# A change to a kernel

A Trainium2 kernel in Tile for eight cores. Each change is traced through the code before it is run; then its result is given, and at the end why.

## The inputs

From the reference program:

~~~python
kernel_name = 'mk_sandwich_d1_jaxref_r4_e0faea'
~~~

The reference program's inputs, by name, type and shape, before any split over the cores:

~~~text
L0_attn_x: bfloat16 [2, 4096, 256]
L0_attn_pos_phases: bfloat16 [4096, 256]
L0_attn_Wpv: bfloat16 [256, 256]
L0_attn_bpv: bfloat16 [256]
L0_attn_Wk: bfloat16 [256, 256]
L0_attn_bk: bfloat16 [256]
L0_attn_Wkv: bfloat16 [256, 256]
L0_attn_bkv: bfloat16 [256]
L0_attn_Wg1: bfloat16 [512, 256]
L0_attn_bg1: bfloat16 [256]
L0_attn_Wg2: bfloat16 [256, 1]
L0_attn_bg2: bfloat16 [1]
L0_attn_Wb1: bfloat16 [256, 128]
L0_attn_bb1: bfloat16 [128]
L0_attn_Wb2: bfloat16 [128, 2]
L0_attn_bb2: bfloat16 [2]
L0_attn_ln_g: bfloat16 [256]
L0_attn_ln_b: bfloat16 [256]
L0_attn_Wo: bfloat16 [256, 256]
L0_attn_bo: bfloat16 [256]
L0_ffn_Wq: bfloat16 [256, 512]
L0_ffn_bq: bfloat16 [512]
L0_ffn_K1: bfloat16 [64, 32]
L0_ffn_K2: bfloat16 [64, 32]
L0_ffn_W_up: bfloat16 [16384, 256]
L0_ffn_W_down: bfloat16 [16384, 256]
~~~

## The kernel

This version passes the check below.

~~~python
from contextlib import ExitStack
import numpy as np
import concourse.bass as bass
from concourse import mybir
F32 = mybir.dt.float32
BF = mybir.dt.bfloat16
I32 = mybir.dt.int32
A = mybir.AluOpType
AF = mybir.ActivationFunctionType
E = mybir.EngineType
PI = float(np.pi)
EPS = 1e-5
NT = 8
CT = 2
NCH = NT // CT
TC = CT * 128
NH = CT * 8
SIG = 19.0
BELL = 2 / np.sqrt(np.pi)
ONE = 1.125
LSH = 10
LPL = 8
MAGIC = 12582912.0
SPI = 3.1415925
def input_shard_spec():
    return {"L0_attn_pos_phases": (("core_b", "hbm"), None)}
def kernel(tc, ins, outs):
    nc = tc.nc
    V, S, G, T = nc.vector, nc.scalar, nc.gpsimd, nc.tensor
    out = outs[0][:, :, :].rearrange("b l d -> (b l) d")
    xf = ins["L0_attn_x"][:, :, :].rearrange("b l d -> (b l) d")
    g = lambda n: ins["L0_attn_" + n]
    f = lambda n: ins["L0_ffn_" + n]
    mask = np.zeros((8, 128), np.float32)
    for p in range(8):
        for r in range(8):
            if r < p and r // 4 == p // 4:
                mask[p, 64 + r] = 1.0
                mask[p, 96 + r] = 1.0
    mask_d = nc.inline_tensor(mask, name="carry_mask")
    with ExitStack() as ctx:
        cp = ctx.enter_context(tc.sbuf_pool(name="const", bufs=1))
        pp = ctx.enter_context(tc.psum_pool(name="ps", bufs=2))
        fa = ctx.enter_context(tc.sbuf_pool(name="ffa", bufs=1))
        att_cm = tc.sbuf_pool(name="att", bufs=1)
        ap = att_cm.__enter__()
        ctx.enter_context(tc.manual_schedule(engines={E.Activation, E.DVE, E.PE, E.Pool}))
        def ptile(tag, dt=F32):
            w = {"one": 512, "hold": 512, "big": 1024}[tag]
            return pp.tile([128, w * (2 if dt == BF else 1)], dt, name="ps_" + tag + ("b" if dt == BF else ""), tag=tag, bufs=2)
        def wload(pool, name, src, k, n, eng):
            t = pool.tile([128, k, n], BF, name=name)
            eng.dma_start(out=t[:], in_=src[:, :].rearrange("(k p) n -> p k n", p=128))
            return t
        pid = nc.sync.partition_id()
        pp_in = ap.tile([128, NT, 256], BF, name="pp_in")
        S.dma_start(out=pp_in[:], in_=g("pos_phases")[:, :].rearrange("(i p) d -> p i d", p=128))
        wg1 = wload(ap, "wg1", g("Wg1"), 4, 256, S)
        xnt = ap.tile([128, 2, (NT + 1) * 128], BF, name="xnt")
        ght = ap.tile([128, 2, 1024], BF, name="ght")
        bht = ap.tile([128, 1024], BF, name="bht")
        wa = ap.tile([128, 2, 512], BF, name="wa")
        wb1 = ap.tile([128, 2, 128], BF, name="wb1")
        wkv = ap.tile([128, 2, 256], BF, name="wkv")
        PH = lambda n, dt, b: ap.tile([128, 2, 256], dt, name=n, bufs=b)
        rr = [PH("rr", F32, 4) for _ in range(4)]
        ab = [PH("ab", F32, 4) for _ in range(4)]
        x = ap.tile([128, NT + 1, 256], BF, name="x")
        V.memset(x[:, NT, :], 0.0)
        for h in range(2):
            nc.sync.dma_start(out=x[:, 4 * h:4 * h + 4, :], in_=xf[bass.ds(pid * 1024 + 512 * h, 512), :].rearrange("(i p) d -> p i d", p=128))
        nc.sync.dma_start(out=x[0:1, NT, :], in_=xf[bass.ds(((pid + 1) % 8) * 1024, 1), :])
        nc.sync.dma_start(out=x[1:2, NT, :], in_=xf[bass.ds((pid // 4) * 4096, 1), :])
        bcols = cp.tile([128, 16], BF, name="bcols")
        nc.sync.dma_start(out=bcols[:, 0:2], in_=g("bg1")[:].rearrange("(m p) -> p m", p=128))
        nc.sync.dma_start(out=wa[:, :, 256:512], in_=g("Wk")[:, :].rearrange("(k p) n -> p k n", p=128))
        nc.sync.dma_start(out=wa[:, :, 0:256], in_=g("Wpv")[:, :].rearrange("(k p) n -> p k n", p=128))
        nc.sync.dma_start(out=wkv[:], in_=g("Wkv")[:, :].rearrange("(k p) n -> p k n", p=128))
        nc.sync.dma_start(out=wb1[:], in_=g("Wb1")[:, :].rearrange("(k p) n -> p k n", p=128))
        nc.sync.dma_start(out=bcols[:, 2:3], in_=g("bb1")[:].rearrange("(m p) -> p m", p=128))
        wg2 = wload(ap, "wg2", g("Wg2"), 2, 1, nc.sync)
        nc.sync.dma_start(out=bcols[:, 11:12], in_=g("bg2")[:].unsqueeze(0).to_broadcast([128, 1]))
        wb2 = wload(ap, "wb2", g("Wb2"), 1, 2, nc.sync)
        nc.sync.dma_start(out=bcols[:, 12:14], in_=g("bb2")[:].unsqueeze(0).to_broadcast([128, 2]))
        brow = ap.tile([128, 768], BF, name="brow")
        for j, n in enumerate(("bpv", "bk", "bkv")):
            S.dma_start(out=brow[:, j * 256:(j + 1) * 256], in_=g(n)[:].unsqueeze(0).to_broadcast([128, 256]))
        mcol = ap.tile([128, 1], F32, name="mcol")
        nc.sync.dma_start(out=mcol[:], in_=mask_d[bass.ds(pid, 1), :].rearrange("o p -> p o"))
        wo_in = wload(ap, "wo_in", g("Wo"), 2, 256, nc.sync)
        nc.sync.dma_start(out=bcols[:, 7:9], in_=g("ln_g")[:].rearrange("(m p) -> p m", p=128))
        nc.sync.dma_start(out=bcols[:, 9:11], in_=g("ln_b")[:].rearrange("(m p) -> p m", p=128))
        borow = ap.tile([1, 256], BF, name="borow")
        nc.sync.dma_start(out=borow[:], in_=g("bo")[:].unsqueeze(0))
        wq = wload(cp, "wq", f("Wq"), 2, 512, nc.sync)
        nc.sync.dma_start(out=bcols[:, 3:7], in_=f("bq")[:].rearrange("(m p) -> p m", p=128))
        kk = ap.tile([128, 32], BF, name="kk")
        nc.sync.dma_start(out=kk[0:64, :], in_=f("K1")[:, :])
        nc.sync.dma_start(out=kk[64:128, :], in_=f("K2")[:, :])
        wd = ap.tile([128, 32, 256], BF, name="wd")
        nc.sync.dma_start(out=wd[:], in_=f("W_down")[0:4096, :].rearrange("(p l) d -> p l d", l=32))
        S.preload_act_table_set("sqrt_and_others")
        idn = cp.tile([128, 128], BF, name="idn")
        idf = cp.tile([128, 128], F32, name="idf")
        G.memset(idf[:], 0.0)
        G.affine_select(out=idf[:], in_=idf[:], compare_op=A.not_equal, fill=1.0, base=0, pattern=[[-1, 128]], channel_multiplier=1)
        ones = ap.tile([128, 128], BF, name="ones")
        V.memset(ones[:], 1.0)
        epsc = cp.tile([128, 1], F32, name="epsc")
        V.memset(epsc[:], EPS)
        V.tensor_copy(out=idn[:], in_=idf[:])
        tri_i = ap.tile([128, 128], BF, name="tri_i")
        tri_s = ap.tile([128, 128], BF, name="tri_s")
        G.affine_select(out=tri_i[:], in_=ones[:], compare_op=A.is_ge, fill=0.0, base=0, pattern=[[1, 128]], channel_multiplier=-1)
        G.affine_select(out=tri_s[:], in_=ones[:], compare_op=A.is_gt, fill=0.0, base=0, pattern=[[1, 128]], channel_multiplier=-1)
        iota = cp.tile([128, 64], I32, name="iota")
        G.iota(iota[:], pattern=[[-1, 64]], base=63, channel_multiplier=0)
        srow = ap.tile([128, 1040], BF, name="srow")
        G.memset(srow[:], 0.0)
        kb = cp.tile([128, 256], BF, name="kb")
        G.memset(kb[:], 0.0)
        ind = ap.tile([128, NT, 9], BF, name="ind")
        V.memset(ind[:], 0.0)
        for j in range(NT):
            V.memset(ind[:, j, j + 1:9], 1.0)
        neghalf = cp.tile([128, 16], F32, name="neghalf")
        V.memset(neghalf[:], -0.5)
        halfpi = cp.tile([128, 1], F32, name="halfpi")
        V.memset(halfpi[:], PI / 2)
        bc = cp.tile([128, 16], F32, name="bc")
        x1 = cp.tile([128, NT, 256], F32, name="x1")
        c3 = cp.tile([128, NT], F32, name="c3")
        xn4t = cp.tile([128, 2, NT * 128], BF, name="xn4t")
        wdt = cp.tile([128, 2, 32, 128], BF, name="wdt")
        def stats(pool, srcs, tag, bufs=2):
            n = len(srcs)
            st = pool.tile([128, n, 6], F32, name="st" + tag, bufs=bufs)
            mv = pool.tile([128, n, 2], F32, name="mv" + tag, bufs=bufs)
            for i, s in enumerate(srcs):
                V.bn_stats(out=st[:, i, :], in_=s)
                V.bn_aggr(out=mv[:, i, :], in_=st[:, i, :])
            return mv
        def rstd(pool, mv, n, tag, bufs=2):
            rs = pool.tile([128, n], F32, name="rs" + tag, bufs=bufs)
            S.activation(out=rs[:], in_=mv[:, :, 1], func=AF.Sqrt, bias=epsc[:])
            V.reciprocal(out=rs[:], in_=rs[:])
            return rs
        mm = T.matmul
        xna = ap.tile([128, NT + 1, 256], BF, name="xna")
        warm = ap.tile([128, 512], BF, name="warm")
        V.memset(warm[:], 0.0)
        def keep_warm(n):
            pw = ptile("big")
            for _ in range(n):
                mm(pw[:, 0:512], ones[:], warm[:], start=True, stop=True)
        keep_warm(30)
        def norm1(grp):
            mv1 = stats(ap, [x[:, i, :] for i in grp], "1" + str(grp[0]), 1)
            rs1 = rstd(ap, mv1, len(grp), "1" + str(grp[0]), 1)
            for n, i in enumerate(grp):
                V.tensor_scalar(out=xna[:, i, :], in0=x[:, i, :], scalar1=mv1[:, n, 0:1], scalar2=rs1[:, n:n + 1], op0=A.subtract, op1=A.mult)
                pt = ptile("one", BF)
                for k in range(2):
                    T.transpose(pt[:, k * 128:(k + 1) * 128], xna[:, i, k * 128:(k + 1) * 128], idn[:])
                S.copy(out=xnt[:, :, i * 128:(i + 1) * 128], in_=pt[:, 0:256].rearrange("p (k t) -> p k t", k=2))
        norm1(range(0, 4))
        norm1(range(4, NT + 1))
        S.preload_act_table_set("gelu_and_others")
        V.tensor_copy(out=bc[:, 0:3], in_=bcols[:, 0:3])
        for c in range(4):
            ppc = pp_in[:, 2 * c:2 * c + 2, :]
            G.tensor_scalar(out=ab[c][:], in0=ppc, scalar1=1.0 / (2 * PI), scalar2=MAGIC, op0=A.mult, op1=A.add)
            G.tensor_scalar(out=ab[c][:], in0=ab[c][:], scalar1=1.0, scalar2=-MAGIC, op0=A.mult, op1=A.add)
            V.scalar_tensor_tensor(out=rr[c][:], in0=ab[c][:], scalar=-2.0 * PI, in1=ppc, op0=A.mult, op1=A.add)
            V.tensor_scalar(out=ab[c][:].bitcast(I32), in0=rr[c][:].bitcast(I32), scalar1=0x7fffffff, scalar2=None, op0=A.bitwise_and)
        gh0 = ap.tile([128, 2, 1], BF, name="gh0")
        for c in range(2):
            for m in range(2):
                pg = ptile(("one", "hold")[c])
                for k in range(4):
                    mm(pg[:], wg1[:, k, m * 128:(m + 1) * 128], xnt[:, k % 2, c * 512 + 1 - k // 2:c * 512 + 513 - k // 2], start=(k == 0), stop=(k == 3))
                S.activation(out=ght[:, m, c * 512:(c + 1) * 512], in_=pg[:], func=AF.Gelu, bias=bc[:, m:m + 1])
        p0 = ptile("one")
        for m in range(2):
            for k in range(2):
                mm(p0[:, m:m + 1], wg1[:, k, m * 128:(m + 1) * 128], xnt[:, k, 1025:1026], start=(k == 0), stop=(k == 1))
        for m in range(2):
            S.activation(out=gh0[:, m, :], in_=p0[:, m:m + 1], func=AF.Gelu, bias=bc[:, m:m + 1])
        for c in range(2):
            pb = ptile(("one", "hold")[c])
            for k in range(2):
                mm(pb[:], wb1[:, k, :], xnt[:, k, c * 512:(c + 1) * 512], start=(k == 0), stop=(k == 1))
            S.activation(out=bht[:, c * 512:(c + 1) * 512], in_=pb[:], func=AF.Gelu, bias=bc[:, 2:3])
        plg = ptile("one")
        for i in range(NT):
            for m in range(2):
                mm(plg[:, i:i + 1], ght[:, m, i * 128:(i + 1) * 128], wg2[:, m, :], start=(m == 0), stop=(m == 1))
        for m in range(2):
            mm(plg[:, 8:9], gh0[:, m, :].to_broadcast([128, 128]), wg2[:, m, :], start=(m == 0), stop=(m == 1))
        V.tensor_scalar(out=bc[:, 11:14], in0=bcols[:, 11:14], scalar1=0.5, scalar2=None, op0=A.mult)
        V.tensor_tensor(out=bc[:, 14:15], in0=bc[:, 13:14], in1=bc[:, 12:13], op=A.subtract)
        gt = ap.tile([128, 9], F32, name="gt")
        S.preload_act_table_set("silu_and_others")
        S.activation(out=gt[:], in_=plg[:, 0:9], func=AF.Tanh, bias=bc[:, 11:12], scale=0.5)
        gate = ap.tile([128, 9], F32, name="gate")
        V.tensor_scalar(out=gate[:], in0=gt[:], scalar1=0.5, scalar2=0.5, op0=A.mult, op1=A.add)
        gateb = ap.tile([128, 8], BF, name="gateb")
        V.tensor_copy(out=gateb[:], in_=gate[:, 0:8])
        plb = ptile("one")
        for i in range(NT):
            mm(plb[:, 2 * i:2 * i + 2], bht[:, i * 128:(i + 1) * 128], wb2[:, 0, :], start=True, stop=True)
        lb = ap.tile([128, NT, 2], F32, name="lb")
        ld = ap.tile([128, NT], F32, name="ld")
        a1 = ap.tile([128, NT], F32, name="a1")
        a2 = ap.tile([128, NT], F32, name="a2")
        tr = ap.tile([128, NT, 4, 256], BF, name="tr")
        xq = ap.tile([128, NT, 4, 256], BF, name="xq")
        hold = {}
        pf = []
        def values(p):
            th, tab, pvv, kvv = PH("th", F32, 2), PH("tab", F32, 2), PH("pvv", BF, 2), PH("kvv", BF, 2)
            hold[p] = th, tab, pvv, kvv
            for u in range(2):
                i = 2 * p + u
                pa = ptile("big")
                for k in range(2):
                    mm(pa[:, 0:512], xnt[:, k, i * 128:(i + 1) * 128], wa[:, k, :], start=(k == 0), stop=False)
                mm(pa[:, 0:512], idn[:], brow[:, 0:512], start=False, stop=True)
                for k in range(2):
                    mm(pa[:, 512:768], xnt[:, k, i * 128 + 1:i * 128 + 129], wkv[:, k, :], start=(k == 0), stop=False)
                mm(pa[:, 512:768], idn[:], brow[:, 512:768], start=False, stop=True)
                S.activation(out=th[:, u, :], in_=pa[:, 256:512], func=AF.Tanh)
                S.copy(out=pvv[:, u, :], in_=pa[:, 0:256])
                V.tensor_scalar(out=kvv[:, u, :], in0=pa[:, 512:768], scalar1=gate[:, i:i + 1], scalar2=None, op0=A.mult)
            V.tensor_scalar(out=tab[:].bitcast(I32), in0=th[:].bitcast(I32), scalar1=0x7fffffff, scalar2=None, op0=A.bitwise_and)
            cs = slice(2 * p, 2 * p + 2)
            S.activation(out=tr[:, cs, 1, :], in_=rr[p][:], func=AF.Sin, scale=1.0 - 1e-6)
            S.activation(out=tr[:, cs, 0, :], in_=ab[p][:], func=AF.Sin, scale=-1.0, bias=halfpi[:])
        def products(p):
            th, tab, pvv, kvv = hold.pop(p)
            cs = slice(2 * p, 2 * p + 2)
            S.activation(out=tr[:, cs, 3, :], in_=th[:], func=AF.Sin, scale=SPI)
            S.activation(out=tr[:, cs, 2, :], in_=tab[:], func=AF.Sin, scale=-SPI, bias=halfpi[:])
            for q, v in enumerate((pvv, kvv)):
                for u in range(2):
                    i = 2 * p + u
                    V.tensor_tensor(out=xq[:, i, 2 * q:2 * q + 2, :], in0=tr[:, i, 2 * q:2 * q + 2, :], in1=v[:, u, :].unsqueeze(1).to_broadcast([128, 2, 256]), op=A.mult)
        def prefix(p):
            if p == 0:
                pf.extend((ptile("hold"), ptile("hold"), ptile("one")))
            for j in (2 * p, 2 * p + 1):
                for h in range(2):
                    mm(pf[h][0:9, :], ind[:, j, :], xq[:, j, 2 * h:2 * h + 2, :].rearrange("p a d -> p (a d)"), start=(j == 0), stop=(j == NT - 1))
                mm(pf[2][0:9, 0:1], ind[:, j, :], gateb[:, j:j + 1], start=(j == 0), stop=(j == NT - 1))
        values(0)
        for p in range(1, 4):
            values(p)
            products(p - 1)
            if p == 1:
                V.tensor_copy(out=lb[:], in_=plb[:, 0:16].rearrange("p (i c) -> p i c", c=2))
                V.tensor_tensor(out=ld[:], in0=lb[:, :, 1], in1=lb[:, :, 0], op=A.subtract)
                S.activation(out=ld[:], in_=ld[:], func=AF.Tanh, bias=bc[:, 14:15], scale=0.5)
            if p > 1:
                prefix(p - 2)
        products(3)
        prefix(2)
        prefix(3)
        S.copy(out=srow[0:9, 1024:1025], in_=pf[2][0:9, 0:1])
        for h in range(2):
            S.copy(out=srow[0:9, h * 512:(h + 1) * 512], in_=pf[h][0:9, :])
        V.tensor_tensor(out=srow[32:41, 1024:1025], in0=pf[2][0:9, 0:1], in1=srow[0:9, 1024:1025], op=A.subtract)
        for h in range(2):
            V.tensor_tensor(out=srow[32:41, h * 512:(h + 1) * 512], in0=pf[h][0:9, :], in1=srow[0:9, h * 512:(h + 1) * 512], op=A.subtract)
        with tc.collective(replica_groups=[list(range(8))], shared_outs=[srow[64:72, :], srow[96:104, :]], sems=1) as cc:
            n = cc.remote_dma_broadcast_einops(srow[64:72, :], srow[8:9, :], remote_sem=cc.sems[0], repeat="R p f -> S (R p) f")
            n += cc.remote_dma_broadcast_einops(srow[96:104, :], srow[40:41, :], remote_sem=cc.sems[0], repeat="R p f -> S (R p) f")
            cc.wait_inc(cc.sems[0], n, acquire=[srow[64:72, :], srow[96:104, :]])
        S.preload_act_table_set("sqrt_and_others")
        def wd_transpose(n):
            k, l0 = n // 4, n % 4 * 8
            pt = ptile("big", BF)
            for l in range(8):
                T.transpose(pt[:, l * 128:(l + 1) * 128], wd[:, l0 + l, k * 128:(k + 1) * 128], idn[:])
            S.copy(out=wdt[:, k, l0:l0 + 8, :], in_=pt[:, 0:1024].rearrange("p (l e) -> p l e", l=8))
        V.tensor_scalar(out=a1[:], in0=ld[:], scalar1=-0.5 / 16, scalar2=0.5 / 16, op0=A.mult, op1=A.add)
        V.tensor_scalar(out=a2[:], in0=ld[:], scalar1=0.5 / 16, scalar2=0.5 / 16, op0=A.mult, op1=A.add)
        selc = ap.tile([128, NT], F32, name="selc")
        V.tensor_tensor(out=selc[:], in0=idf[:, 0:8], in1=idf[:, 32:40], op=A.add)
        V.tensor_scalar(out=selc[:], in0=selc[:], scalar1=mcol[:], scalar2=None, op0=A.add)
        sel = ap.tile([128, NT, 128], BF, name="sel")
        V.tensor_copy(out=sel[:], in_=selc[:].unsqueeze(2).to_broadcast([128, NT, 128]))
        dgs = ap.tile([128, NT, 2, 128], BF, name="dgs")
        for i in range(NT):
            V.tensor_scalar(out=dgs[:, i, 0, :], in0=idn[:], scalar1=a1[:, i:i + 1], scalar2=None, op0=A.mult)
        V.tensor_copy(out=bc[:, 3:11], in_=bcols[:, 3:11])
        wo = ap.tile([128, 2, 256], BF, name="wo")
        for k in range(2):
            V.tensor_scalar(out=wo[:, k, :], in0=wo_in[:, k, :], scalar1=bc[:, 7 + k:8 + k], scalar2=None, op0=A.mult)
        crow = ap.tile([128, 256], BF, name="crow")
        G.memset(crow[:], 0.0)
        pr = ptile("one")
        for k in range(2):
            mm(pr[0:1, 0:256], bcols[:, 9 + k:10 + k], wo_in[:, k, :], start=(k == 0), stop=False)
        mm(pr[0:1, 0:256], ones[0:1, 0:1], borow[:], start=False, stop=True)
        S.copy(out=crow[0:1, :], in_=pr[0:1, 0:256])
        for n in range(4):
            wd_transpose(n)
        ktp = ptile("one", BF)
        T.transpose(ktp[0:32, 0:128], kk[:], idn[:])
        for q in range(4):
            V.tensor_copy(out=kb[q * 32:(q + 1) * 32, q * 64:(q + 1) * 64], in_=ktp[0:32, (q % 2) * 64:(q % 2) * 64 + 64])
        pgc = ptile("one")
        for i in range(NT):
            mm(pgc[:, i:i + 1], tri_s[:], gateb[:, i:i + 1], start=True, stop=False)
            mm(pgc[:, i:i + 1], sel[0:104, i, :], srow[0:104, 1024:1025], start=False, stop=True)
        gc = ap.tile([128, NT], F32, name="gc")
        V.tensor_scalar(out=gc[:], in0=pgc[:, 0:8], scalar1=gate[:, 8:9], scalar2=1.0, op0=A.add, op1=A.max)
        S.activation(out=gc[:], in_=gc[:], func=AF.Sqrt)
        V.reciprocal(out=gc[:], in_=gc[:])
        V.tensor_tensor(out=a2[:], in0=a2[:], in1=gc[:], op=A.mult)
        for i in range(NT):
            V.tensor_scalar(out=dgs[:, i, 1, :], in0=idn[:], scalar1=a2[:, i:i + 1], scalar2=None, op0=A.mult)
        W = {}
        def pcm(i):
            if i >= NT:
                return
            W["pc", i] = pc = ptile("big")
            for h in range(2):
                mm(pc[:, h * 512:(h + 1) * 512], (tri_i, tri_s)[h][:], xq[:, i, 2 * h:2 * h + 2, :].rearrange("p a d -> p (a d)"), start=True, stop=False)
            for h in range(2):
                mm(pc[:, h * 512:(h + 1) * 512], sel[0:104, i, :], srow[0:104, h * 512:(h + 1) * 512], start=False, stop=True)
        def blend(i):
            g_, u = i // 2, i % 2
            pc = W.pop(("pc", i))
            if u == 0:
                W["pbl", g_] = ptile("one")
            pbl = W["pbl", g_]
            pr_ = ap.tile([128, 4, 256], BF, name="prod", bufs=2)
            V.tensor_tensor(out=pr_[:], in0=pc[:].rearrange("p (a d) -> p a d", a=4), in1=tr[:, i, :, :], op=A.mult)
            for a in range(4):
                mm(pbl[:, u * 256:(u + 1) * 256], dgs[:, i, a // 2, :], pr_[:, a, :], start=(a == 0), stop=(a == 3))
        def root(mv, tag):
            rs = ap.tile([128, 2], F32, name="rs" + tag, bufs=3)
            S.activation(out=rs[:], in_=mv[:, :, 1], func=AF.Sqrt, bias=epsc[:])
            return rs
        def ln2a(g_):
            pbl = W["pbl", g_]
            W["mv2", g_] = mv2 = stats(ap, [pbl[:, u * 256:(u + 1) * 256] for u in range(2)], "2", 3)
            W["rs2", g_] = root(mv2, "2")
        def ln2b(g_):
            pbl, mv2, rs2 = W.pop(("pbl", g_)), W["mv2", g_], W["rs2", g_]
            V.reciprocal(out=rs2[:], in_=rs2[:])
            nm = ap.tile([128, 2], F32, name="nm2", bufs=3)
            V.scalar_tensor_tensor(out=nm[:], in0=mv2[:, :, 0], scalar=-1.0, in1=rs2[:], op0=A.mult, op1=A.mult)
            z = ap.tile([128, 2, 256], BF, name="z", bufs=2)
            for u in range(2):
                S.activation(out=z[:, u, :], in_=pbl[:, u * 256:(u + 1) * 256], func=AF.Identity, scale=rs2[:, u:u + 1], bias=nm[:, u:u + 1])
            pt = ptile("one", BF)
            for u in range(2):
                for k in range(2):
                    T.transpose(pt[:, (2 * k + u) * 128:(2 * k + u + 1) * 128], z[:, u, k * 128:(k + 1) * 128], idn[:])
            zt = ap.tile([128, 2, 256], BF, name="zt", bufs=2)
            S.copy(out=zt[:], in_=pt[:, 0:512].rearrange("p (k t) -> p k t", k=2))
            W["po", g_] = po = ptile("hold")
            for u in range(2):
                o = po[:, u * 256:(u + 1) * 256]
                mm(o, ones[:], crow[:], start=True, stop=False)
                mm(o, idn[:], xna[:, 2 * g_ + u, :], start=False, stop=False)
                for k in range(2):
                    mm(o, zt[:, k, u * 128:(u + 1) * 128], wo[:, k, :], start=False, stop=(k == 1))
        def ln3a(g_):
            po = W["po", g_]
            W["mv3", g_] = mv3 = stats(ap, [po[:, u * 256:(u + 1) * 256] for u in range(2)], "3", 3)
            W["rs3", g_] = root(mv3, "3")
        def res1a(g_):
            po, mv3, rs3 = W.pop(("po", g_)), W["mv3", g_], W["rs3", g_]
            V.reciprocal(out=rs3[:], in_=rs3[:])
            for u in range(2):
                i = 2 * g_ + u
                V.scalar_tensor_tensor(out=x1[:, i, :], in0=po[:, u * 256:(u + 1) * 256], scalar=rs3[:, u:u + 1], in1=x[:, i, :], op0=A.mult, op1=A.add)
            V.tensor_tensor(out=c3[:, 2 * g_:2 * g_ + 2], in0=mv3[:, :, 0], in1=rs3[:], op=A.mult)
            W["mv4", g_] = mv4 = stats(ap, [x1[:, 2 * g_ + u, :] for u in range(2)], "4", 3)
            W["rs4", g_] = root(mv4, "4")
        def res1b(g_):
            mv4, rs4 = W["mv4", g_], W["rs4", g_]
            V.reciprocal(out=rs4[:], in_=rs4[:])
            nm = ap.tile([128, 2], F32, name="nm4", bufs=3)
            V.scalar_tensor_tensor(out=nm[:], in0=mv4[:, :, 0], scalar=-1.0, in1=rs4[:], op0=A.mult, op1=A.mult)
            W["xn4", g_] = xn4 = ap.tile([128, 2, 256], BF, name="xn4", bufs=2)
            for u in range(2):
                G.tensor_scalar(out=xn4[:, u, :], in0=x1[:, 2 * g_ + u, :], scalar1=rs4[:, u:u + 1], scalar2=nm[:, u:u + 1], op0=A.mult, op1=A.add)
        def tr4(g_):
            xn4 = W.pop(("xn4", g_))
            pt = ptile("one", BF)
            for u in range(2):
                for k in range(2):
                    T.transpose(pt[:, (2 * k + u) * 128:(2 * k + u + 1) * 128], xn4[:, u, k * 128:(k + 1) * 128], idn[:])
            S.copy(out=xn4t[:, :, g_ * 256:(g_ + 1) * 256], in_=pt[:, 0:512].rearrange("p (k t) -> p k t", k=2))
        hib = fa.tile([128, CT, 128], BF, name="hib")
        lof = fa.tile([128, CT, 128], F32, name="lof")
        G.memset(hib[:], -1.0)
        G.memset(lof[:], 1000.0)
        slots = lambda t: t[:, :, 0:80]
        heads = lambda t: t[:].rearrange("p (i h) k -> p i (h k)", i=CT)
        def select_pieces(c):
            t0 = c * TC
            st = {}
            def queries():
                st["qt"] = qt = fa.tile([128, 4, TC], BF, name="qt", bufs=1)
                for m in range(4):
                    pq = ptile("one")
                    for k in range(2):
                        mm(pq[:, 0:TC], wq[:, k, m * 128:(m + 1) * 128], xn4t[:, k, t0:t0 + TC], start=(k == 0), stop=(k == 1))
                    S.activation(out=qt[:, m, :], in_=pq[:, 0:TC], func=AF.Identity, bias=bc[:, 3 + m:4 + m])
                st["top"] = fa.tile([128, NH, 2, 16], F32, name="top", bufs=1)
            def pack(i):
                psc = ptile("big")
                for m in range(4):
                    mm(psc[:, m * 256:(m + 1) * 256], st["qt"][:, m, i * 128:(i + 1) * 128], kb[:], start=True, stop=True)
                st["spk"] = spk = fa.tile([128, 16, 64], F32, name="spk", bufs=2)
                V.scalar_tensor_tensor(out=spk[:].bitcast(I32), in0=psc[:].rearrange("p (a b) -> p a b", b=64).bitcast(I32), scalar=-64, in1=iota[:].unsqueeze(1).to_broadcast([128, 16, 64]), op0=A.bitwise_and, op1=A.bitwise_or)
            def tops(i, s0, s1):
                spk = st["spk"]
                tp_ = [st["top"][:, i * 8 + s // 2, s % 2, :] for s in range(16)]
                for s in range(s0, s1):
                    V.max(out=tp_[s][:, 0:8], in_=spk[:, s, :])
                for s in range(s0, s1):
                    V.match_replace(out=spk[:, s, :], in_to_replace=tp_[s][:, 0:8], in_values=spk[:, s, :], imm_value=-3.0e38)
                for s in range(s0, s1):
                    V.max(out=tp_[s][:, 8:16], in_=spk[:, s, :])
            def combine():
                top = st["top"]
                ic1 = fa.tile([128, NH, 10], I32, name="ic1")
                ic2 = fa.tile([128, NH, 10], I32, name="ic2")
                V.tensor_scalar(out=ic1[:], in0=top[:, :, 0, 0:10].bitcast(I32), scalar1=63, scalar2=6, op0=A.bitwise_and, op1=A.logical_shift_left)
                V.tensor_scalar(out=ic2[:], in0=top[:, :, 1, 0:10].bitcast(I32), scalar1=63, scalar2=None, op0=A.bitwise_and)
                v1 = fa.tile([128, NH, 10], F32, name="v1")
                v2 = fa.tile([128, NH, 10], F32, name="v2")
                G.tensor_tensor(out=v1[:], in0=top[:, :, 0, 0:10], in1=top[:, :, 0, 0:1].to_broadcast([128, NH, 10]), op=A.subtract)
                V.scalar_tensor_tensor(out=v2[:], in0=top[:, :, 1, 0:10], scalar=-1.0 / 64, in1=top[:, :, 1, 0:1].to_broadcast([128, NH, 10]), op0=A.add, op1=A.subtract)
                cv = fa.tile([128, NH, 28], F32, name="cv")
                ci = fa.tile([128, NH, 28], I32, name="ci")
                for (o, n, sl1, sl2) in ((0, 10, slice(0, 1), slice(0, 10)), (10, 9, slice(1, 10), slice(0, 1)), (19, 4, slice(1, 2), slice(1, 5)), (23, 2, slice(2, 3), slice(1, 3)), (25, 2, slice(3, 5), slice(1, 2))):
                    bcst = lambda t, sl: t[:, :, sl] if sl.stop - sl.start == n else t[:, :, sl].to_broadcast([128, NH, n])
                    V.tensor_tensor(out=cv[:, :, o:o + n], in0=bcst(v1, sl1), in1=bcst(v2, sl2), op=A.add)
                    G.tensor_tensor(out=ci[:, :, o:o + n], in0=bcst(ic1, sl1), in1=bcst(ic2, sl2), op=A.add)
                key = fa.tile([128, NH, 28], F32, name="key")
                V.scalar_tensor_tensor(out=key[:, :, 0:27].bitcast(I32), in0=cv[:, :, 0:27].bitcast(I32), scalar=-4096, in1=ci[:, :, 0:27], op0=A.bitwise_and, op1=A.bitwise_or)
                kt = fa.tile([128, NH, 10], F32, name="kt")
                V.tensor_copy(out=kt[:, :, 0:1], in_=key[:, :, 0:1])
                V.tensor_tensor(out=kt[:, :, 1:2], in0=key[:, :, 1:2], in1=key[:, :, 10:11], op=A.max)
                V.tensor_tensor(out=key[:, :, 10:11], in0=key[:, :, 1:2], in1=key[:, :, 10:11], op=A.min)
                for s in range(NH):
                    V.max(out=kt[:, s, 2:10], in_=key[:, s, 2:27])
                kv = fa.tile([128, NH, 10], F32, name="kv")
                V.tensor_scalar(out=kv[:].bitcast(I32), in0=kt[:].bitcast(I32), scalar1=-4096, scalar2=None, op0=A.bitwise_and)
                hi = fa.tile([128, NH, 10], I32, name="hi")
                lo = fa.tile([128, NH, 10], I32, name="lo")
                V.tensor_scalar(out=hi[:], in0=kt[:].bitcast(I32), scalar1=4095, scalar2=5, op0=A.bitwise_and, op1=A.logical_shift_right)
                V.tensor_scalar(out=lo[:], in0=kt[:].bitcast(I32), scalar1=31, scalar2=None, op0=A.bitwise_and)
                V.tensor_scalar(out=slots(hib), in0=heads(hi), scalar1=-1.0, scalar2=127.0, op0=A.mult, op1=A.add)
                st["lo"] = lo
                st["kv"] = kv
            def onehots(L, R, part):
                kv = st["kv"]
                def high(j0, j1):
                    for j in range(j0, j1):
                        V.tensor_scalar(out=L[:, j, :], in0=st["hit"][:], scalar1=float(j), scalar2=ONE, op0=A.is_equal, op1=A.mult)
                if part == 0:
                    st["ee"] = ee = fa.tile([128, NH, 10], F32, name="ee")
                    S.activation(out=ee[:], in_=kv[:], func=AF.Exp)
                    ph = ptile("one", BF)
                    for i in range(CT):
                        T.transpose(ph[:, i * 128:(i + 1) * 128], hib[:, i, :], idn[:])
                    st["hit"] = hit = fa.tile([128, TC], BF, name="hit", bufs=2)
                    V.tensor_copy(out=hit[:], in_=ph[:, 0:TC])
                    for j in range(128 - LSH - LPL, 128 - LSH):
                        G.tensor_scalar(out=L[:, j, :], in0=hit[:], scalar1=float(j), scalar2=ONE, op0=A.is_equal, op1=A.mult)
                    zz = fa.tile([128, NH], F32, name="zz")
                    V.tensor_reduce(out=zz[:], in_=ee[:], op=A.add, axis=mybir.AxisListType.X)
                    S.activation(out=zz[:], in_=zz[:], func=AF.Ln)
                    V.tensor_scalar(out=slots(lof), in0=heads(st["lo"]), scalar1=-1.0, scalar2=31.0, op0=A.mult, op1=A.add)
                    high(0, 1)
                    V.tensor_tensor(out=ee[:], in0=zz[:].unsqueeze(2).to_broadcast([128, NH, 10]), in1=kv[:], op=A.subtract)
                    V.tensor_scalar(out=ee[:], in0=ee[:], scalar1=float(np.log(BELL * ONE)), scalar2=81.0, op0=A.add, op1=A.min)
                    S.activation(out=ee[:], in_=ee[:], func=AF.Ln)
                    S.activation(out=ee[:], in_=ee[:], func=AF.Exp, scale=0.5)
                    S.preload_act_table_set("erf_derivative")
                    high(1, 7)
                    V.scalar_tensor_tensor(out=slots(lof), in0=heads(ee), scalar=1.0 / SIG, in1=slots(lof), op0=A.mult, op1=A.add)
                    st["pl"] = pl = ptile("hold")
                    for i in range(CT):
                        T.transpose(pl[:, i * 128:(i + 1) * 128], lof[:, i, :], idf[:])
                    for j in range(128 - LSH, 128):
                        S.activation(out=L[:, j, :], in_=hit[:], func=AF.Derivative_Erf, scale=SIG, bias=-SIG * j)
                    for j in range(32):
                        S.activation(out=R[:, j, :], in_=pl[:, 0:TC], func=AF.Derivative_Erf, scale=SIG, bias=-SIG * j)
                    high(7, 60)
                else:
                    high(60, 128 - LSH - LPL)
                    pw = ptile("big")
                    for j in range(2, 32):
                        mm(pw[:, 0:TC], idn[:], R[:, j, :], start=True, stop=True)
            pieces = [queries]
            for i in range(CT):
                pieces.append(lambda i=i: pack(i))
                for s in range(0, 16, 4):
                    pieces.append(lambda i=i, s=s: tops(i, s, s + 4))
            pieces.append(combine)
            return pieces, onehots
        class Feed:
            def __init__(self, pieces):
                self.p = list(pieces)
            def __call__(self, n):
                for _ in range(min(n, len(self.p))):
                    self.p.pop(0)()
        pieces, onehots = select_pieces(0)
        feed = Feed(pieces)
        pcm(0)
        pcm(1)
        ok = lambda g_: 0 <= g_ < 4
        for k in range(7):
            if ok(k - 3):
                tr4(k - 3)
            if ok(k - 2):
                ln3a(k - 2)
            if ok(k - 1):
                ln2a(k - 1)
            if ok(k):
                blend(2 * k)
                pcm(2 * k + 2)
            if k >= 4:
                feed(1)
            if ok(k - 1):
                ln2b(k - 1)
            if ok(k - 2):
                res1a(k - 2)
            if ok(k):
                blend(2 * k + 1)
                pcm(2 * k + 3)
            if k >= 3:
                feed(1)
            if ok(k - 2):
                res1b(k - 2)
            if k >= 4:
                feed(1)
                wd_transpose(k)
        wd_transpose(7)
        att_cm.__exit__(None, None, None)
        fp = ctx.enter_context(tc.sbuf_pool(name="ffn", bufs=1, reuse_waits="tile"))
        hhs = [fp.tile([128, 32, TC], BF, name="hh%d" % i) for i in range(2)]
        wup = fp.tile([128, 32, 256], BF, name="wup")
        nc.sync.dma_start(out=wup[:], in_=f("W_up")[0:4096, :].rearrange("(p l) d -> p l d", l=32))
        L = fp.tile([128, 128, TC], BF, name="L")
        R = fp.tile([128, 32, TC], BF, name="R")
        def hidden(c, n):
            l = 4 * n
            phh = ptile("big")
            for q in range(4):
                for k in range(2):
                    mm(phh[:, q * TC:(q + 1) * TC], wdt[:, k, l + q, :], xn4t[:, k, c * TC:(c + 1) * TC], start=(k == 0), stop=(k == 1))
            S.activation(out=hhs[c % 2][:, l:l + 4, :], in_=phh[:].rearrange("p (q t) -> p q t", q=4), func=AF.Gelu)
        def gate_group(c, w, eng):
            pg = ptile("big")
            for t in range(32):
                mm(pg[:, t * 32:(t + 1) * 32], L[:, :, w * 32 + t], R[:, :, w * 32 + t], start=True, stop=True)
            gs = fp.tile([128, 32, 32], BF, name="gs", bufs=2)
            S.copy(out=gs[:], in_=pg[:].rearrange("p (t l) -> p l t", l=32))
            hv = hhs[c % 2][:, :, w * 32:(w + 1) * 32]
            eng.tensor_tensor(out=hv, in0=hv, in1=gs[:], op=A.mult)
        oo = out.rearrange("(r j p) d -> p r j d", r=8, p=128)
        def project(c, i):
            W["pu", i] = pu = ptile("hold")
            for l in range(32):
                mm(pu[:, 0:256], hhs[c % 2][:, l, i * 128:(i + 1) * 128], wup[:, l, :], start=(l == 0), stop=(l == 31))
        def ln5(c, i, og, fast=False):
            pu = W["pu", i]
            ti = c * CT + i
            mv5 = stats(fp, [pu[:, 0:256]], "5")
            rs5 = fp.tile([128, 2], F32, name="rs5", bufs=2)
            if fast:
                S.activation(out=rs5[:, 0:1], in_=mv5[:, :, 1], func=AF.Sqrt, bias=epsc[:])
                V.reciprocal(out=rs5[:, 0:1], in_=rs5[:, 0:1])
            else:
                G.tensor_scalar(out=rs5[:, 0:1], in0=mv5[:, 0, 1:2], scalar1=1.0, scalar2=EPS, op0=A.mult, op1=A.add)
                G.tensor_tensor(out=rs5[:, 0:1], in0=rs5[:, 0:1], in1=neghalf[:, 0:1], op=A.pow)
            sh = fp.tile([128, 1], F32, name="sh", bufs=2)
            t5 = fp.tile([128, 256], F32, name="t5", bufs=2)
            if fast:
                V.scalar_tensor_tensor(out=sh[:], in0=mv5[:, 0, 0:1], scalar=rs5[:, 0:1], in1=c3[:, ti:ti + 1], op0=A.mult, op1=A.add)
                V.scalar_tensor_tensor(out=t5[:], in0=pu[:, 0:256], scalar=rs5[:, 0:1], in1=x1[:, ti, :], op0=A.mult, op1=A.add)
                V.tensor_scalar(out=og[:, i, :], in0=t5[:], scalar1=sh[:], scalar2=None, op0=A.subtract)
                return
            G.tensor_scalar(out=rs5[:, 1:2], in0=rs5[:, 0:1], scalar1=-1.0, scalar2=0.0, op0=A.mult, op1=A.add)
            G.tensor_tensor(out=sh[:], in0=mv5[:, 0, 0:1], in1=rs5[:, 0:1], op=A.mult)
            G.tensor_tensor(out=sh[:], in0=sh[:], in1=c3[:, ti:ti + 1], op=A.add)
            S.activation(out=t5[:], in_=pu[:, 0:256], func=AF.Identity, scale=rs5[:, 1:2], bias=sh[:])
            G.tensor_tensor(out=og[:, i, :], in0=x1[:, ti, :], in1=t5[:], op=A.subtract)
        def gather(og, c, i, n):
            ev = fp.tile([128, 8, n, 256], BF, name="ev%d" % i, tag="ev%d" % i, bufs=1)
            with tc.collective(replica_groups=[list(range(8))], shared_outs=[ev[:]], sems=1) as cc:
                k = cc.remote_dma_broadcast_einops(ev[:], og[:, i:i + n, :], remote_sem=cc.sems[0], repeat="R p c f -> S p R c f")
                cc.wait_inc(cc.sems[0], k, acquire=[ev[:]])
            t = c * CT + i
            for r in range(8):
                nc.sync.dma_start(out=oo[:, r, t:t + n, :], in_=ev[:, r, :, :])
        S.preload_act_table_set("gelu_and_others")
        nxt = select_pieces(1)
        for n in range(8):
            hidden(0, n)
            feed(1)
        nxt[0].pop(0)()
        feed(99)
        S.preload_act_table_set("natural_log_exp_and_others")
        onehots(L, R, 0)
        onehots(L, R, 1)
        for c in range(NCH):
            last = c == NCH - 1
            pieces, onehots = ([], None) if last else nxt
            feed = Feed(pieces)
            og = fp.tile([128, CT, 256], BF, name="og", bufs=2)
            S.preload_act_table_set("sqrt_and_others" if last else "gelu_and_others")
            feed(2)
            for w in range(8):
                gate_group(c, w, V if last else G)
                feed(2)
                if not last:
                    for n in ((0,), (1,), (2,), (3,), (4,), (5,), (6, 7), ())[w]:
                        hidden(c + 1, n)
                    if w == 6:
                        if c + 2 < NCH:
                            nxt = select_pieces(c + 2)
                            nxt[0].pop(0)()
                        S.preload_act_table_set("natural_log_exp_and_others")
                if last and w == 5:
                    project(c, 0)
                if last and w == 7:
                    ln5(c, 0, og, True)
                    gather(og, c, 0, 1)
            if last:
                project(c, 1)
                ln5(c, 1, og, True)
                gather(og, c, 1, 1)
            else:
                onehots(L, R, 0)
                project(c, 0)
                ln5(c, 0, og)
                project(c, 1)
                onehots(L, R, 1)
                ln5(c, 1, og)
                gather(og, c, 0, 2)
~~~

## The check

Each version is built for the chip and then run in the instruction-level simulator with its race detector on. The run must end, and the outputs must be finite and agree with the reference within bounds. A version can fail by a data race, a semaphore race, a deadlock, NaN or inf, wrong values, a read of memory that it has not written, or a refusal by the build. The simulator fills memory that was never written with NaN and refuses most reads of bytes that still belong to an earlier tile. Tile gives a tile its slot at its first write; tiles of one tag take their slots in the order in which the code first writes them, while other ready work may be reordered; a deadlock over slots is found when the kernel is built.

## Change 1, to the kernel above

~~~diff
--- before.py
+++ after.py
@@ -18,7 +18,7 @@
 SIG = 19.0
 BELL = 2 / np.sqrt(np.pi)
 ONE = 1.125
-LSH = 10
+LSH = 13
 LPL = 8
 MAGIC = 12582912.0
 SPI = 3.1415925
@@ -413,14 +413,15 @@
                         mm(pq[:, 0:TC], wq[:, k, m * 128:(m + 1) * 128], xn4t[:, k, t0:t0 + TC], start=(k == 0), stop=(k == 1))
                     S.activation(out=qt[:, m, :], in_=pq[:, 0:TC], func=AF.Identity, bias=bc[:, 3 + m:4 + m])
                 st["top"] = fa.tile([128, NH, 2, 16], F32, name="top", bufs=1)
-            def pack(i):
-                psc = ptile("big")
-                for m in range(4):
-                    mm(psc[:, m * 256:(m + 1) * 256], st["qt"][:, m, i * 128:(i + 1) * 128], kb[:], start=True, stop=True)
-                st["spk"] = spk = fa.tile([128, 16, 64], F32, name="spk", bufs=2)
-                V.scalar_tensor_tensor(out=spk[:].bitcast(I32), in0=psc[:].rearrange("p (a b) -> p a b", b=64).bitcast(I32), scalar=-64, in1=iota[:].unsqueeze(1).to_broadcast([128, 16, 64]), op0=A.bitwise_and, op1=A.bitwise_or)
+            def pack(i, h):
+                psc = ptile("one")
+                for m in range(2):
+                    mm(psc[:, m * 256:(m + 1) * 256], st["qt"][:, 2 * h + m, i * 128:(i + 1) * 128], kb[:], start=True, stop=True)
+                if h == 0:
+                    st["spk", i] = fa.tile([128, 16, 64], F32, name="spk", bufs=2)
+                V.scalar_tensor_tensor(out=st["spk", i][:, 8 * h:8 * h + 8, :].bitcast(I32), in0=psc[:].rearrange("p (a b) -> p a b", b=64).bitcast(I32), scalar=-64, in1=iota[:].unsqueeze(1).to_broadcast([128, 8, 64]), op0=A.bitwise_and, op1=A.bitwise_or)
             def tops(i, s0, s1):
-                spk = st["spk"]
+                spk = st["spk", i]
                 tp_ = [st["top"][:, i * 8 + s // 2, s % 2, :] for s in range(16)]
                 for s in range(s0, s1):
                     V.max(out=tp_[s][:, 0:8], in_=spk[:, s, :])
@@ -436,14 +437,14 @@
                 V.tensor_scalar(out=ic2[:], in0=top[:, :, 1, 0:10].bitcast(I32), scalar1=63, scalar2=None, op0=A.bitwise_and)
                 v1 = fa.tile([128, NH, 10], F32, name="v1")
                 v2 = fa.tile([128, NH, 10], F32, name="v2")
-                G.tensor_tensor(out=v1[:], in0=top[:, :, 0, 0:10], in1=top[:, :, 0, 0:1].to_broadcast([128, NH, 10]), op=A.subtract)
+                V.tensor_tensor(out=v1[:], in0=top[:, :, 0, 0:10], in1=top[:, :, 0, 0:1].to_broadcast([128, NH, 10]), op=A.subtract)
                 V.scalar_tensor_tensor(out=v2[:], in0=top[:, :, 1, 0:10], scalar=-1.0 / 64, in1=top[:, :, 1, 0:1].to_broadcast([128, NH, 10]), op0=A.add, op1=A.subtract)
                 cv = fa.tile([128, NH, 28], F32, name="cv")
                 ci = fa.tile([128, NH, 28], I32, name="ci")
                 for (o, n, sl1, sl2) in ((0, 10, slice(0, 1), slice(0, 10)), (10, 9, slice(1, 10), slice(0, 1)), (19, 4, slice(1, 2), slice(1, 5)), (23, 2, slice(2, 3), slice(1, 3)), (25, 2, slice(3, 5), slice(1, 2))):
                     bcst = lambda t, sl: t[:, :, sl] if sl.stop - sl.start == n else t[:, :, sl].to_broadcast([128, NH, n])
                     V.tensor_tensor(out=cv[:, :, o:o + n], in0=bcst(v1, sl1), in1=bcst(v2, sl2), op=A.add)
-                    G.tensor_tensor(out=ci[:, :, o:o + n], in0=bcst(ic1, sl1), in1=bcst(ic2, sl2), op=A.add)
+                    V.tensor_tensor(out=ci[:, :, o:o + n], in0=bcst(ic1, sl1), in1=bcst(ic2, sl2), op=A.add)
                 key = fa.tile([128, NH, 28], F32, name="key")
                 V.scalar_tensor_tensor(out=key[:, :, 0:27].bitcast(I32), in0=cv[:, :, 0:27].bitcast(I32), scalar=-4096, in1=ci[:, :, 0:27], op0=A.bitwise_and, op1=A.bitwise_or)
                 kt = fa.tile([128, NH, 10], F32, name="kt")
@@ -469,41 +470,45 @@
                 if part == 0:
                     st["ee"] = ee = fa.tile([128, NH, 10], F32, name="ee")
                     S.activation(out=ee[:], in_=kv[:], func=AF.Exp)
+                    V.tensor_scalar(out=slots(lof), in0=heads(st["lo"]), scalar1=-1.0, scalar2=31.0, op0=A.mult, op1=A.add)
+                    zz = fa.tile([128, NH], F32, name="zz")
+                    V.tensor_reduce(out=zz[:], in_=ee[:], op=A.add, axis=mybir.AxisListType.X)
+                    S.activation(out=zz[:], in_=zz[:], func=AF.Ln)
+                    V.tensor_tensor(out=ee[:], in0=zz[:].unsqueeze(2).to_broadcast([128, NH, 10]), in1=kv[:], op=A.subtract)
+                    V.tensor_scalar(out=ee[:], in0=ee[:], scalar1=float(np.log(BELL * ONE)), scalar2=81.0, op0=A.add, op1=A.min)
+                    S.activation(out=ee[:], in_=ee[:], func=AF.Ln)
+                    S.activation(out=ee[:], in_=ee[:], func=AF.Exp, scale=0.5)
+                    S.preload_act_table_set("erf_derivative")
+                    V.scalar_tensor_tensor(out=slots(lof), in0=heads(ee), scalar=1.0 / SIG, in1=slots(lof), op0=A.mult, op1=A.add)
+                elif part == 1:
                     ph = ptile("one", BF)
                     for i in range(CT):
                         T.transpose(ph[:, i * 128:(i + 1) * 128], hib[:, i, :], idn[:])
                     st["hit"] = hit = fa.tile([128, TC], BF, name="hit", bufs=2)
                     V.tensor_copy(out=hit[:], in_=ph[:, 0:TC])
+                    st["pl"] = pl = ptile("one")
+                    for i in range(CT):
+                        T.transpose(pl[:, i * 128:(i + 1) * 128], lof[:, i, :], idf[:])
+                elif part == 2:
+                    hit = st["hit"]
                     for j in range(128 - LSH - LPL, 128 - LSH):
                         G.tensor_scalar(out=L[:, j, :], in0=hit[:], scalar1=float(j), scalar2=ONE, op0=A.is_equal, op1=A.mult)
-                    zz = fa.tile([128, NH], F32, name="zz")
-                    V.tensor_reduce(out=zz[:], in_=ee[:], op=A.add, axis=mybir.AxisListType.X)
-                    S.activation(out=zz[:], in_=zz[:], func=AF.Ln)
-                    V.tensor_scalar(out=slots(lof), in0=heads(st["lo"]), scalar1=-1.0, scalar2=31.0, op0=A.mult, op1=A.add)
-                    high(0, 1)
-                    V.tensor_tensor(out=ee[:], in0=zz[:].unsqueeze(2).to_broadcast([128, NH, 10]), in1=kv[:], op=A.subtract)
-                    V.tensor_scalar(out=ee[:], in0=ee[:], scalar1=float(np.log(BELL * ONE)), scalar2=81.0, op0=A.add, op1=A.min)
-                    S.activation(out=ee[:], in_=ee[:], func=AF.Ln)
-                    S.activation(out=ee[:], in_=ee[:], func=AF.Exp, scale=0.5)
-                    S.preload_act_table_set("erf_derivative")
-                    high(1, 7)
-                    V.scalar_tensor_tensor(out=slots(lof), in0=heads(ee), scalar=1.0 / SIG, in1=slots(lof), op0=A.mult, op1=A.add)
-                    st["pl"] = pl = ptile("hold")
-                    for i in range(CT):
-                        T.transpose(pl[:, i * 128:(i + 1) * 128], lof[:, i, :], idf[:])
                     for j in range(128 - LSH, 128):
                         S.activation(out=L[:, j, :], in_=hit[:], func=AF.Derivative_Erf, scale=SIG, bias=-SIG * j)
-                    for j in range(32):
-                        S.activation(out=R[:, j, :], in_=pl[:, 0:TC], func=AF.Derivative_Erf, scale=SIG, bias=-SIG * j)
-                    high(7, 60)
+                    for j in range(24):
+                        S.activation(out=R[:, j, :], in_=st["pl"][:, 0:TC], func=AF.Derivative_Erf, scale=SIG, bias=-SIG * j)
+                    high(0, 75)
                 else:
-                    high(60, 128 - LSH - LPL)
+                    for j in range(24, 32):
+                        S.activation(out=R[:, j, :], in_=st["pl"][:, 0:TC], func=AF.Derivative_Erf, scale=SIG, bias=-SIG * j)
+                    high(75, 128 - LSH - LPL)
                     pw = ptile("big")
-                    for j in range(2, 32):
+                    for j in range(4, 32):
                         mm(pw[:, 0:TC], idn[:], R[:, j, :], start=True, stop=True)
             pieces = [queries]
             for i in range(CT):
-                pieces.append(lambda i=i: pack(i))
+                for h in range(2):
+                    pieces.append(lambda i=i, h=h: pack(i, h))
                 for s in range(0, 16, 4):
                     pieces.append(lambda i=i, s=s: tops(i, s, s + 4))
             pieces.append(combine)
@@ -612,26 +617,28 @@
         nxt[0].pop(0)()
         feed(99)
         S.preload_act_table_set("natural_log_exp_and_others")
-        onehots(L, R, 0)
-        onehots(L, R, 1)
+        for part in range(4):
+            onehots(L, R, part)
         for c in range(NCH):
             last = c == NCH - 1
             pieces, onehots = ([], None) if last else nxt
             feed = Feed(pieces)
             og = fp.tile([128, CT, 256], BF, name="og", bufs=2)
             S.preload_act_table_set("sqrt_and_others" if last else "gelu_and_others")
-            feed(2)
+            feed(3)
             for w in range(8):
                 gate_group(c, w, V if last else G)
                 feed(2)
                 if not last:
-                    for n in ((0,), (1,), (2,), (3,), (4,), (5,), (6, 7), ())[w]:
+                    for n in ((0,), (1,), (2,), (3,), (4, 5), (6, 7), (), ())[w]:
                         hidden(c + 1, n)
-                    if w == 6:
+                    if w == 5:
                         if c + 2 < NCH:
                             nxt = select_pieces(c + 2)
                             nxt[0].pop(0)()
                         S.preload_act_table_set("natural_log_exp_and_others")
+                    if w == 6:
+                        onehots(L, R, 0)
                 if last and w == 5:
                     project(c, 0)
                 if last and w == 7:
@@ -642,10 +649,11 @@
                 ln5(c, 1, og, True)
                 gather(og, c, 1, 1)
             else:
-                onehots(L, R, 0)
+                onehots(L, R, 1)
                 project(c, 0)
+                onehots(L, R, 2)
                 ln5(c, 0, og)
                 project(c, 1)
-                onehots(L, R, 1)
+                onehots(L, R, 3)
                 ln5(c, 1, og)
                 gather(og, c, 0, 2)
~~~

### Trace

1. The diff, in order.
 - `LSH` goes from 10 to 13, which moves the split of the 128 rows of `L` between ScalarE, Pool and VectorE.
 - `pack(i)` becomes `pack(i, h)`. PSUM tag "big" becomes "one", and `spk` is stored under `("spk", i)`.
 - In `combine`, `v1` and the five `ci` adds move from `G` to `V`.
 - `onehots` goes from two parts to four. `pl` moves from tag "hold" to "one", and the `high` ranges and the warm-up count change.
 - The `pieces` list gets two packs per `i`.
 - The first `onehots` calls become a loop over four parts, and `feed(2)` before the w loop becomes `feed(3)`.
 - The `hidden` schedule is compressed. `select_pieces(c + 2)` and the table preload move to w=5, and part 0 moves to w=6.
 - Parts 1 to 3 are interleaved with `project` and `ln5`.

2. Rows of `L`. ScalarE writes `range(128 - LSH, 128)` = 115..127. Pool writes `range(128 - LSH - LPL, 128 - LSH)` = 107..114. VectorE writes `high(0, 75)` and `high(75, 107)`. The union is 0..127 with no overlap. `R` gets 0..23 in part 2 and 24..31 in part 3. Are rows 115..117 equal in value to the others? Derivative_Erf at a match gives 1.12838, and bf16 spacing there is 1/128, so it stores as 1.125 = `ONE`. Off a match the argument is at least 19 in size, which gives 0. 19*115 = 2185 is exact in fp32, and the Trainium skill gives the affine as one fused multiply-add with a single rounding. Values agree.

3. `pack` shapes. `psc` is [128, 512] fp32, one bank. Two matmuls of 256 columns fill it, and `rearrange(b=64)` gives 8 groups. The old `m` covered groups 4m..4m+3. The new `2 * h + m` with output `8 * h:8 * h + 8` covers groups 0..7 and 8..15, the same map. Both matmuls carry start=True in one bank: does the second clear harm the first? The PSUM page says only bits are cleared, not data, and neither group accumulates further, so no harm. `if h == 0` allocates `spk` before h=1 uses it, and `tops` reads `st["spk", i]` after both packs in list order.

4. Feed counts. The pieces are 1 + 2*(2+4) + 1 = 14. In the attention loop `feed(1)` runs at k=3 once and at k=4,5,6 twice more each from the k>=4 lines plus once from k>=3: 1 + 3*3 = 10. The hidden loop supplies eight more, so `combine` runs on its fourth. `queries` of chunk 1 is popped afterwards, so `qt` and `top` (bufs=1) are reallocated after their last readers.
 In the c loop 13 pieces remain. `feed(3)` and two per w give 3 + 2*5 = 13 at w=4, so `combine` of c+1 is done at w=4. At w=5 `queries` of c+2 may take `qt` and `top`, and at w=6 `onehots(L, R, 0)` finds `st["kv"]` and `st["lo"]` set. The name `onehots` was bound at the loop top, so reassigning `nxt` at w=5 does not switch closures. At c=2 `nxt` stays, but at c=3 it is unused.

5. Slots of tag "one" (two) in the attention loop. Could `pack` in "one" close a cycle with `pbl`? At k=3, `blend(6)` takes `pbl` 3 while `pbl` 2 is live. `ln2b(2)` reads `pbl` 2 before `feed(1)` runs, so `queries` meets one held tile, `pbl` 3.
 At k=4, `tr4(1)` uses the other slot and its `S.copy` frees it. `pack(0, 0)` takes that slot and is freed by its `V.scalar_tensor_tensor`, which comes before the `ln2b(3)` instructions on `V` that need `pbl` 3's statistics. Then `ln2b(3)` reads `pbl` 3 and its `pt` has a slot. The later pack at k=4 and those at k=5 and 6 meet no held `pbl`. At most two are live at any program point, and each release precedes the next claim in program order, so no cycle.

6. `pl` in "one" across parts 1 to 3. Part 1 first writes `ph`, whose only reader is the copy to `hit`, then `pl`. Between part 1 and the end of part 3 the calls are `project` (tag "hold"), `ln5` (no PSUM tile) and `pw` ("big"). The next "one" request is `pack` in the next trip's `feed(3)`, after part 3's last read. The w=5 `queries` tiles precede part 1. In the c loop, tag "hold" now carries only the two `pu` tiles. No cycle.

7. Readers and writers moved in time. Part 0 at w=6 writes `lof`. Its earlier readers are the `pl` transposes of the previous chunk, traced in the previous trip, so Tile orders them. Is `L` or `R` written before `gate_group(c, 7)` reads it? Part 0 touches neither, and parts 2 and 3 stand after the w loop, so the write follows the reads. `hib` is written by `combine` at w=4 and read by `ph` in part 1. The next `combine` comes a trip later. `ee`, `zz` and `kv` (bufs=1) end their life in part 0. `hit` is written in part 1 and read in parts 2 and 3 through `st["hit"]`.

8. The order inside part 0: Exp to `ee`, `slots(lof)` from `lo`, reduce, Ln of `zz`, `ee = zz - kv`, add and min, Ln, Exp, then `lof += ee / SIG`. These are the same operations on the same inputs in dependency order. `lof` is base first, then the increment, as before.

9. Table sets. Gelu ends with `hidden(c + 1, 6)` and 7 at w=5, and the natural_log_exp preload comes after them. Exp and Ln run at w=6, then erf_derivative is preloaded. At w=7 `gate_group` does `S.copy` under that set: is copy there? The Trainium skill's ScalarE page states that cheap functions such as copy and identity are filler in every set. `ln5` uses Identity. Gelu is preloaded at the next trip's top. The `hidden` tuples list 0..7 once each, and part 3's remaining `R` rows run before that preload.

10. Legality of ops moved to `V`. `v1` is an fp32 subtract of SBUF operands starting at partition 0. The `ci` adds are int32 with sums at most 63*64 + 63 = 4095. The VectorE computes integers in fp32, exact below 2^24 by the Trainium skill, so the indices stay exact. All inputs start in one quadrant, so the mixed-quadrant hang does not apply.

11. Space. cp about 32456 bytes, fa about 26048 (`spk` 8192 included), fp about 151808 (`L` 65536, `hh` 32768, `wup` and `R` 16384 each, `ev0` 8192, `ev1` 4096, rest small). Together they make 210312 against about 212,800. The diff adds no tag and enlarges none: `spk`, `hit`, `ee` and `zz` keep shape and bufs. Three new bias values (115..117) cost at most a few words, if they are stored at all. PSUM stays 2 + 2 + 4 banks.

12. Warm-up: `pw` reads `R[:, j]` for 4..31 in part 3, all written by then, and nothing reads `pw`. The engines listed in `manual_schedule` keep program order, and no wait is removed by hand.

13. Weighing. The riskiest new access is `pl` held in "one" through two projections, with `pack` sharing that tag. It closes because `project` uses `ptile("hold")` and the next "one" claim follows part 3. The second risk, part 0 at w=6, closes on the count 3 + 2*5 = 13. No fault was met on any step, so the forecast is that it passes.

Verdict before the run: it passes the check (chance of passing: 91 in 100).

### Result

The version was refused by the build.

~~~text
AssertionError: integer add on dt.int32: in0 coalesces to more than two free dims as uint16 limbs (BoxedI64Pairs([[320, 128], [20, 16], [0, 10], [1, 2]])); slice it so at most one free dim is strided
~~~

## Trying a fix

The build refuses an integer add whose `in0` needs more than two free dims once int32 is split into uint16 limbs. The printed pairs `[[320, 128], [20, 16], [0, 10], [1, 2]]` are those of `in0`. An `ic1` tile of `[128, NH, 10]` with `NH` = 16 has rows of 16 * 10 * 2 = 320 limbs and heads 20 limbs apart. `bcst(ic1, sl1)` with `slice(0, 1)` and n = 10 supplies the step 0, and the two limbs supply `[1, 2]`. That is the first of the five `ci` adds, which the change moved from `G` to `V`; step 10 weighed exactness, not this lowering.
A repair can form the same sums without the limb path. Slicing per head would multiply the instructions. GpSimd adds 32-bit integers natively, so only this line returns to `G`. The loop covers all five adds. `v1` is fp32 and stays on `V`.

~~~diff
--- before.py
+++ after.py
@@ -445,5 +445,5 @@
                     bcst = lambda t, sl: t[:, :, sl] if sl.stop - sl.start == n else t[:, :, sl].to_broadcast([128, NH, n])
                     V.tensor_tensor(out=cv[:, :, o:o + n], in0=bcst(v1, sl1), in1=bcst(v2, sl2), op=A.add)
-                    V.tensor_tensor(out=ci[:, :, o:o + n], in0=bcst(ic1, sl1), in1=bcst(ic2, sl2), op=A.add)
+                    G.tensor_tensor(out=ci[:, :, o:o + n], in0=bcst(ic1, sl1), in1=bcst(ic2, sl2), op=A.add)
                 key = fa.tile([128, NH, 28], F32, name="key")
                 V.scalar_tensor_tensor(out=key[:, :, 0:27].bitcast(I32), in0=cv[:, :, 0:27].bitcast(I32), scalar=-4096, in1=ci[:, :, 0:27], op0=A.bitwise_and, op1=A.bitwise_or)
~~~

The five adds take the form that built before the change, and no other integer add was moved to `V`. Tile orders `ic1` and `ic2` before them and `key` after them, and no slot or byte is added. The remaining risk is a fault the refusal hid: `pack` and `pl` sharing tag "one", or part 0 at w=6. The last `pbl` is released without needing a later pack, and 3 + 2 * 5 = 13 puts `combine` at w=4, so both should hold. Chance of passing: 90 in 100.

The patched version passed the check.

The run confirms that the build accepts the five `ci` adds on `G` and that the rest of change 1 passes; the patched version was not run on a chip. The patch cures the fault for the check. It gives up the part of the change that took these adds off Pool, while `v1` stays on `V`. Slicing the adds per head on `V` would be another mend, not run.

## Why change 1 failed

The deciding rule comes from the message: on VectorE the builder carries an int32 `tensor_tensor` `A.add` as uint16 limbs, and it refuses an operand that keeps more than two free dims. A one-word slice broadcast along a head cannot merge with its neighbours. All five tuples broadcast one operand, so the later adds would likely be refused too (not run). Before the change the adds stood on `G`, where the Trainium skill's GPSIMD page gives a native exact 32-bit add.

On a chip. The build refuses this version, so no program exists and nothing reaches a chip.

The trace in hindsight. Step 10 went wrong. It closed the moved adds with "The VectorE computes integers in fp32, exact below 2^24", taking the engine's arithmetic rule as the builder's rule for an int32 `A.add`. It checked the sums, up to 4095, and the start partitions, but never wrote out the access patterns, where `bcst` adds a zero-step dim. The GPSIMD page marks the exact 32-bit integer add as a Pool feature, a sign that a change of engine alters how the add is carried out.

Step 5 slips in a detail: it speaks of packs at k=5. The feeds give packs `(0, 0)` and `(0, 1)` at k=4, only `tops` at k=5, and both packs of `i=1` at k=6. Its conclusion stands: the patched version keeps this order of packs and passed. The count in step 4 that puts `combine` at w=4 holds as well.

To carry over. When an int32 `tensor_tensor` `A.add` moves from Pool to VectorE, write out each operand's free dims as 16-bit limbs, merge those that can be merged, and expect a refusal if more than two remain in any operand. A zero-step broadcast dim is one that does not merge. Where more than two remain, slice the add as the message asks, or leave it on Pool, which adds 32-bit integers natively.
